# Attention phase: the key and query halves of the rotary and high/low split pipeline are separated and reordered across the vector, gpsimd and tensor engines

A Trainium2 kernel in raw Bass, reviewed for correctness before it was run.

## The reference

~~~python
import numpy as np
import jax
import jax.numpy as jnp
def _softmax(x, axis=-1):
    return jax.nn.softmax(x, axis=axis)
def _gelu(x):
    return jax.nn.gelu(x, approximate=True)
def _silu(x):
    return jax.nn.silu(x)
def _sigmoid(x):
    return jax.nn.sigmoid(x)
def _layernorm(x, axis=-1, eps=1e-05):
    m = jnp.mean(x, axis=axis, keepdims=True)
    v = jnp.var(x, axis=axis, keepdims=True)
    return (x - m) / jnp.sqrt(v + eps)
def _scatter_add(tgt, idx, src, axis=0):
    return tgt.at[idx].add(src)
def _segment_sum(src, seg, n):
    return jax.ops.segment_sum(src, seg, n)
kernel_name = 'mk_flamingo_gated_d2_seqx_r4_65e72b'
def setup_inputs(seed: int=0):
    np.random.seed(seed)
    _w = jnp.asarray
    def _rec_inputs():
        import jax
        import jax.numpy as jnp
        _rk = jax.random.key(seed)
        x = -0.000125 + 0.9999 * jax.random.normal(jax.random.fold_in(_rk, 1), (16, 256, 256), jnp.float32)
        _lenS = 256 - jax.random.randint(jax.random.fold_in(_rk, 7), (16,), 0, max(1, 256 // 4) + 1, jnp.int32)
        _lenS2 = 256 - jax.random.randint(jax.random.fold_in(_rk, 8), (16,), 0, max(1, 256 // 4) + 1, jnp.int32)
        _ctx_1024P = jax.random.normal(jax.random.fold_in(_rk, 11), (16, 16, 256), jnp.float32)
        _ctx_1024c = jax.random.dirichlet(jax.random.fold_in(_rk, 511), 0.3 * jnp.ones((16,), jnp.float32), (16, 256))
        _ctx_1024t = jnp.einsum('bsk,bkd->bsd', _ctx_1024c, _ctx_1024P)
        _ctx_1024t = _ctx_1024t * jax.lax.rsqrt(jnp.mean(jnp.square(_ctx_1024t)) + 1e-12) * 0.953939
        ctx_1024 = -1.52775e-05 + 0.999936 * (_ctx_1024t + 0.3 * jax.random.normal(jax.random.fold_in(_rk, 611), (16, 256, 256), jnp.float32))
        _g = jax.random.normal(jax.random.fold_in(_rk, 9001), (2, 2), jnp.float32)
        _g = jnp.sign(_g) * jnp.maximum(jnp.abs(_g), 1.0) + (_g == 0) * 1.0
        g_xattn = _g[0]
        g_ffn = _g[1]
        return (x, ctx_1024, g_xattn, g_ffn)
    x, ctx_1024, g_xattn, g_ffn = _rec_inputs()
    def _L0_xattn_setup():
        import jax, jax.numpy as jnp
        import numpy as np
        DECAY = 0.9
        key = jax.random.key(seed)
        k1, k2, k3 = jax.random.split(key, 3)
        B, S, D = (8, 1024, 256)
        q = jax.random.normal(k1, (B, S, D), dtype=jnp.float32)
        k = jax.random.normal(k2, (B, S, D), dtype=jnp.float32)
        v = jax.random.normal(k3, (B, S, D), dtype=jnp.float32)
        return {'q': q, 'k': k, 'v': v}
    _L0_xattn_all = _L0_xattn_setup()
    _L0_xattn_in = {k: v for k, v in _L0_xattn_all.items() if k in ()}
    del _L0_xattn_all
    def _L0_ffn_setup():
        import jax, jax.numpy as jnp
        import numpy as np
        BLOCK = 16
        _GRID = jnp.array([0.0, 0.5, 1.0, 1.5, 2.0, 3.0, 4.0, 6.0], dtype=jnp.float32)
        _MID = jnp.array([0.25, 0.75, 1.25, 1.75, 2.5, 3.5, 5.0], dtype=jnp.float32)
        def fp4_quant_dequant(x):
            shape = x.shape
            xb = x.reshape(shape[:-1] + (shape[-1] // BLOCK, BLOCK))
            scale = jnp.max(jnp.abs(xb), axis=-1, keepdims=True) / 6.0
            scale = jnp.maximum(scale, jnp.float32(1e-12))
            xn = xb / scale
            idx = jnp.searchsorted(_MID, jnp.abs(xn))
            q = _GRID[idx] * jnp.sign(xn) * scale
            return q.reshape(shape)
        def fp4_linear(x, w):
            xq = fp4_quant_dequant(x)
            wq = fp4_quant_dequant(w)
            return jnp.einsum('bsk,nk->bsn', xq, wq)
        key = jax.random.key(seed)
        k1, k2, k3, k4 = jax.random.split(key, 4)
        H, I = (256, 704)
        x = jax.random.normal(k1, (4, 1024, H), dtype=jnp.float32)
        w_gate = jax.random.normal(k2, (I, H), dtype=jnp.float32) * 0.02
        w_up = jax.random.normal(k3, (I, H), dtype=jnp.float32) * 0.02
        w_down = jax.random.normal(k4, (H, I), dtype=jnp.float32) * 0.02
        return {'x': x, 'w_gate': w_gate, 'w_up': w_up, 'w_down': w_down}
    _L0_ffn_all = _L0_ffn_setup()
    _L0_ffn_in = {k: v for k, v in _L0_ffn_all.items() if k in ('w_gate', 'w_up', 'w_down')}
    del _L0_ffn_all
    def _L1_xattn_setup():
        import jax, jax.numpy as jnp
        import numpy as np
        ROPE_BASE = 10000.0
        def rotate_half(x):
            d = x.shape[-1] // 2
            return jnp.concatenate([-x[..., d:], x[..., :d]], axis=-1)
        def rope_cos_sin(seq_len, head_dim, dtype=jnp.float32):
            inv_freq = 1.0 / ROPE_BASE ** (jnp.arange(0, head_dim, 2, dtype=jnp.float32) / head_dim)
            t = jnp.arange(seq_len, dtype=jnp.float32)
            freqs = jnp.outer(t, inv_freq)
            emb = jnp.concatenate([freqs, freqs], axis=-1)
            return (jnp.cos(emb).astype(dtype), jnp.sin(emb).astype(dtype))
        def alibi_slopes(num_heads):
            return jnp.asarray([2.0 ** (-8.0 * i / num_heads) for i in range(1, num_heads + 1)], dtype=jnp.float32)
        key = jax.random.key(seed)
        k1, k2, k3 = jax.random.split(key, 3)
        B, T, H = (2, 512, 256)
        return {'q': jax.random.normal(k1, (B, T, H), dtype=jnp.float32), 'k': jax.random.normal(k2, (B, T, H), dtype=jnp.float32), 'v': jax.random.normal(k3, (B, T, H), dtype=jnp.float32), 'num_heads': 16}
    _L1_xattn_all = _L1_xattn_setup()
    _L1_xattn_in = {k: v for k, v in _L1_xattn_all.items() if k in ()}
    del _L1_xattn_all
    def _L1_ffn_setup():
        import jax, jax.numpy as jnp
        import numpy as np
        B, S, N_EMBD = (4, 1024, 256)
        HIDDEN = 4 * N_EMBD
        M_BITS_FC = 3
        M_BITS_PROJ = 3
        BLOCK_K = 32
        def block_quant(v, m_bits, bk):
            *lead, K = v.shape
            vb = v.reshape(*lead, K // bk, bk)
            amax = jnp.max(jnp.abs(vb), axis=-1, keepdims=True)
            tiny = jnp.asarray(2.0 ** (-126), v.dtype)
            e = jnp.floor(jnp.log2(jnp.maximum(amax, tiny)))
            scale = jnp.exp2(e - m_bits)
            q = jnp.round(vb / scale) * scale
            q = vb + jax.lax.stop_gradient(q - vb)
            return q.reshape(v.shape)
        def lowprec_linear(x, w, b, m_bits, bk):
            xq = block_quant(x, m_bits, bk)
            wq = block_quant(w, m_bits, bk)
            return jnp.einsum('bsk,nk->bsn', xq, wq) + b
        key = jax.random.key(seed)
        k0, k1, k2 = jax.random.split(key, 3)
        x = jax.random.normal(k0, (B, S, N_EMBD), jnp.float32)
        w_fc = jax.random.normal(k1, (HIDDEN, N_EMBD), jnp.float32) * (1.0 / np.sqrt(N_EMBD))
        b_fc = jnp.zeros((HIDDEN,), jnp.float32)
        w_proj = jax.random.normal(k2, (N_EMBD, HIDDEN), jnp.float32) * (1.0 / np.sqrt(HIDDEN))
        b_proj = jnp.zeros((N_EMBD,), jnp.float32)
        return {'x': x, 'w_fc': w_fc, 'b_fc': b_fc, 'w_proj': w_proj, 'b_proj': b_proj}
    _L1_ffn_all = _L1_ffn_setup()
    _L1_ffn_in = {k: v for k, v in _L1_ffn_all.items() if k in ('w_fc', 'b_fc', 'w_proj', 'b_proj')}
    del _L1_ffn_all
    return {'x': x, 'ctx_1024': ctx_1024, 'g_xattn': g_xattn, 'g_ffn': g_ffn, 'L0_ffn_w_gate': _L0_ffn_in['w_gate'], 'L0_ffn_w_up': _L0_ffn_in['w_up'], 'L0_ffn_w_down': _L0_ffn_in['w_down'], 'L1_ffn_w_fc': _L1_ffn_in['w_fc'], 'L1_ffn_b_fc': _L1_ffn_in['b_fc'], 'L1_ffn_w_proj': _L1_ffn_in['w_proj'], 'L1_ffn_b_proj': _L1_ffn_in['b_proj']}
def reference(x, ctx_1024, g_xattn, g_ffn, L0_ffn_w_gate, L0_ffn_w_up, L0_ffn_w_down, L1_ffn_w_fc, L1_ffn_b_fc, L1_ffn_w_proj, L1_ffn_b_proj):
    import jax
    import jax.numpy as jnp
    def _L0_xattn_ref(q, k, v):
        import jax, jax.numpy as jnp
        import numpy as np
        DECAY = 0.9
        kv = jnp.swapaxes(k * v, 0, 1)
        def step(r, kv_t):
            r = DECAY * r + kv_t
            return (r, r)
        r0 = jnp.zeros(q.shape[:1] + q.shape[2:], dtype=q.dtype)
        _, rs = jax.lax.scan(step, r0, kv)
        return q * jnp.swapaxes(rs, 0, 1)
    def _L0_ffn_ref(x, w_gate, w_up, w_down):
        import jax, jax.numpy as jnp
        import numpy as np
        BLOCK = 16
        _GRID = jnp.array([0.0, 0.5, 1.0, 1.5, 2.0, 3.0, 4.0, 6.0], dtype=jnp.float32)
        _MID = jnp.array([0.25, 0.75, 1.25, 1.75, 2.5, 3.5, 5.0], dtype=jnp.float32)
        def fp4_quant_dequant(x):
            shape = x.shape
            xb = x.reshape(shape[:-1] + (shape[-1] // BLOCK, BLOCK))
            scale = jnp.max(jnp.abs(xb), axis=-1, keepdims=True) / 6.0
            scale = jnp.maximum(scale, jnp.float32(1e-12))
            xn = xb / scale
            idx = jnp.searchsorted(_MID, jnp.abs(xn))
            q = _GRID[idx] * jnp.sign(xn) * scale
            return q.reshape(shape)
        def fp4_linear(x, w):
            xq = fp4_quant_dequant(x)
            wq = fp4_quant_dequant(w)
            return jnp.einsum('bsk,nk->bsn', xq, wq)
        gate = fp4_linear(x, w_gate)
        y = fp4_linear(x, w_up)
        h = jax.nn.silu(gate) * y
        return fp4_linear(h, w_down)
    def _L1_xattn_ref(q, k, v, num_heads):
        import jax, jax.numpy as jnp
        import numpy as np
        ROPE_BASE = 10000.0
        def rotate_half(x):
            d = x.shape[-1] // 2
            return jnp.concatenate([-x[..., d:], x[..., :d]], axis=-1)
        def rope_cos_sin(seq_len, head_dim, dtype=jnp.float32):
            inv_freq = 1.0 / ROPE_BASE ** (jnp.arange(0, head_dim, 2, dtype=jnp.float32) / head_dim)
            t = jnp.arange(seq_len, dtype=jnp.float32)
            freqs = jnp.outer(t, inv_freq)
            emb = jnp.concatenate([freqs, freqs], axis=-1)
            return (jnp.cos(emb).astype(dtype), jnp.sin(emb).astype(dtype))
        def alibi_slopes(num_heads):
            return jnp.asarray([2.0 ** (-8.0 * i / num_heads) for i in range(1, num_heads + 1)], dtype=jnp.float32)
        B, T, H = q.shape
        nh = num_heads
        hd = H // nh
        q = q.reshape(B, T, nh, hd)
        k = k.reshape(B, T, nh, hd)
        v = v.reshape(B, T, nh, hd)
        cos, sin = rope_cos_sin(T, hd, q.dtype)
        cos = cos[None, :, None, :]
        sin = sin[None, :, None, :]
        q = q * cos + rotate_half(q) * sin
        k = k * cos + rotate_half(k) * sin
        rel = jnp.arange(T)[None, :] - jnp.arange(T)[:, None]
        bias = alibi_slopes(nh)[:, None, None] * rel.astype(q.dtype)
        scale = 1.0 / jnp.sqrt(jnp.asarray(hd, dtype=q.dtype))
        scores = jnp.einsum('bqhd,bkhd->bhqk', q, k) * scale + bias[None]
        attn = jax.nn.softmax(scores, axis=-1)
        out = jnp.einsum('bhqk,bkhd->bqhd', attn, v)
        return out.reshape(B, T, H)
    def _L1_ffn_ref(x, w_fc, b_fc, w_proj, b_proj):
        import jax, jax.numpy as jnp
        import numpy as np
        B, S, N_EMBD = (4, 1024, 256)
        HIDDEN = 4 * N_EMBD
        M_BITS_FC = 3
        M_BITS_PROJ = 3
        BLOCK_K = 32
        def block_quant(v, m_bits, bk):
            *lead, K = v.shape
            vb = v.reshape(*lead, K // bk, bk)
            amax = jnp.max(jnp.abs(vb), axis=-1, keepdims=True)
            tiny = jnp.asarray(2.0 ** (-126), v.dtype)
            e = jnp.floor(jnp.log2(jnp.maximum(amax, tiny)))
            scale = jnp.exp2(e - m_bits)
            q = jnp.round(vb / scale) * scale
            q = vb + jax.lax.stop_gradient(q - vb)
            return q.reshape(v.shape)
        def lowprec_linear(x, w, b, m_bits, bk):
            xq = block_quant(x, m_bits, bk)
            wq = block_quant(w, m_bits, bk)
            return jnp.einsum('bsk,nk->bsn', xq, wq) + b
        h = lowprec_linear(x, w_fc, b_fc, M_BITS_FC, BLOCK_K)
        h = jax.nn.gelu(h, approximate=False)
        return lowprec_linear(h, w_proj, b_proj, M_BITS_PROJ, BLOCK_K)
    x = x + jnp.tanh(g_xattn[0]) * _L0_xattn_ref(_layernorm(x, axis=-1), ctx_1024, ctx_1024)
    x = x + jnp.tanh(g_ffn[0]) * _L0_ffn_ref(_layernorm(x, axis=-1), L0_ffn_w_gate, L0_ffn_w_up, L0_ffn_w_down)
    x = x + jnp.tanh(g_xattn[1]) * _L1_xattn_ref(_layernorm(x, axis=-1), ctx_1024, ctx_1024, 16)
    x = x + jnp.tanh(g_ffn[1]) * _L1_ffn_ref(_layernorm(x, axis=-1), L1_ffn_w_fc, L1_ffn_b_fc, L1_ffn_w_proj, L1_ffn_b_proj)
    return x
_drawn_inputs = setup_inputs
def setup_inputs(seed=0):
    import zlib
    import numpy as np
    out = dict(_drawn_inputs(seed))
    spreads = {'g_ffn': (-1.0, 0.6), 'L1_ffn_b_fc': (0.0, 2.0), 'L1_ffn_b_proj': (0.0, 0.8)}
    factors = {'L0_ffn_w_gate': 8.0, 'L0_ffn_w_up': 8.0, 'L0_ffn_w_down': 8.0}
    for name, (base, spread) in spreads.items():
        noise = np.random.default_rng([zlib.crc32(name.encode()), seed]).standard_normal(out[name].shape)
        drawn = base * np.exp(spread * noise) if base else spread * noise
        out[name] = jnp.asarray(drawn.astype(out[name].dtype))
    for name, factor in factors.items():
        out[name] = (out[name] * factor).astype(out[name].dtype)
    return out
~~~

## The kernel before

This version passed the check below.

Parts that the change does not touch are left out, as marked.

~~~python
from contextlib import ExitStack
import numpy as np
import concourse.bass as bass
from concourse import mybir
F32 = mybir.dt.float32
F32R = mybir.dt.float32r
BF16 = mybir.dt.bfloat16
I32 = mybir.dt.int32
U16 = mybir.dt.uint16
ALU = mybir.AluOpType
ACT = mybir.ActivationFunctionType
X = mybir.AxisListType.X
P = 128
B, T, D = 16, 256, 256
C = T // P
KD = D // P
I0 = 704
HALF = I0 // 2
I1 = 1024
QB0, QB1 = 16, 32
KH0 = (I0 + P - 1) // P
LAST0 = I0 - (KH0 - 1) * P
KH1 = I1 // P
NH = 16
HD = D // NH
PAIRS = NH // 2
SLOT = 64
R_LO, R_HI2, R_BIAS, R_MAX = HD, 2 * HD, 3 * HD, 3 * HD + 2
EPS = 1e-5
DECAY = 0.9
FP4_MAGIC = 1.5 * 2.0 ** 22
BFP_MAGIC = 1.5 * 2.0 ** 20
TINY = 2.0 ** -126
# ... lines 34 to 55 left out
def build(nc, x, ctx_1024, g_xattn, g_ffn, w_gate_up, w_down, w_fc, b_fc, w_proj, b_proj,
# ... lines 57 to 60 left out
    with ExitStack() as keep:
        def sb(name, shape, dt, scope=keep):
            return scope.enter_context(nc.sbuf_tensor(name, shape, dt))
# ... lines 64 to 87 left out
        else:
            with nc.semaphore("dbg") as dbg, nc.Block() as block:
# ... lines 90 to 94 left out
def build_setup(nc, g_xattn, g_ffn, w_gate_up, w_down, w_fc, b_fc, w_proj, b_proj, ident,
# ... lines 96 to 98 left out
    with ExitStack() as ctx:
        def sb(name, shape, dt):
            return ctx.enter_context(nc.sbuf_tensor(name, shape, dt))
        def sem(name):
            return ctx.enter_context(nc.semaphore(name))
# ... lines 104 to 118 left out
        turned = ctx.enter_context(nc.psum_tensor("turned", [P, 4, 512], F32))
# ... lines 120 to 186 left out
        def _(dve):
# ... lines 188 to 196 left out
            for n, (w, width) in enumerate(((w1, N1 * D), (w2, C * I0))):
# ... lines 198 to 210 left out
                nc.vector.tensor_tensor(blocks, codes[:, 0:width].rearrange("p (b e) -> p b e", e=QB0),
                                        amax[:, 0:nb].unsqueeze(2).to_broadcast([P, nb, QB0]), ALU.mult).then_inc(w_ready, 1)
                dve.wait_ge(w_ready, n + 1)
            for n, (w, wq, width) in enumerate(((w3, w3q, I1 // P * D), (w4, w4q, C * I1))):
# ... lines 215 to 222 left out
                nc.vector.tensor_tensor(wq[:, 0:width].rearrange("p (b e) -> p b e", e=QB1), blocks, magic_b,
                                        ALU.subtract).then_inc(w_ready, 1)
                dve.wait_ge(w_ready, 3 + n)
            dve.wait_ge(bias_loaded, 32)
# ... lines 227 to 232 left out
V_IN = ["x_stats0", "x_stats1", "x_aggr0", "x_aggr1", "x_var", "x_norm0", "x_norm1", "x_mix",
        "y_stats0", "y_stats1", "y_aggr0", "y_aggr1", "y_var", "y_norm0", "y_norm1",
        "y_amax", "y_scale", "y_rinv", "y_pow2", "y_magic", "y_up", "y_codes"]
G_IN = ["x_rstd", "x_sum", "y_rstd", "y_scaled", "y_deq"]
V_HID = ["mul0", "mul1", "mul2", "mul3", "amax", "scale", "rinv", "pow2", "magic", "up", "codes"]
G_HID = ["scaled", "deq"]
def build_layer0(nc, x_v, ctx_v, xres, ctx_res, gates, idf, neg_half, w1t, w2t, dec, tiles):
    with ExitStack() as ctx:
        def sb(name, shape, dt):
            return ctx.enter_context(nc.sbuf_tensor(name, shape, dt))
        def psum(name, shape, dt=F32):
            return ctx.enter_context(nc.psum_tensor(name, shape, dt))
        def sem(name):
            return ctx.enter_context(nc.semaphore(name))
# ... lines 247 to 377 left out
        def _(act):
# ... lines 379 to 417 left out
            hidden_out(Batch(B // 2 - 1, 1))
        @block.gpsimd
        def _(pool):
            def rstd_of(b, ln, name, var_step):
                pool.wait_ge(v_in, upto(V_IN, b, var_step))
                nc.gpsimd.tensor_tensor(rstd[:, b.par, ln], var[:, b.par, ln], neg_half[:, :], ALU.pow).then_inc(g_in, 1)
            def input_a(b):
                rstd_of(b, 0, "x_rstd", "x_var")
                pool.wait_ge(v_in, upto(V_IN, b, "x_mix"))
                nc.gpsimd.tensor_tensor(tiles(xres, b), tiles(xres, b), mix[:, b.par], ALU.add).then_inc(g_in, 1)
                rstd_of(b, 1, "y_rstd", "y_var")
                pool.wait_ge(v_in, upto(V_IN, b, "y_rinv"))
                nc.gpsimd.tensor_tensor(
                    ys[:, b.par].rearrange("p c (q e) -> p (c q) e", e=QB0),
                    yn[:, b.par].rearrange("p c (q e) -> p (c q) e", e=QB0),
                    yrinv[:, b.par].unsqueeze(2).to_broadcast([P, C * D // QB0, QB0]), ALU.mult).then_inc(g_in, 1)
            def input_b(b):
                pool.wait_ge(v_in, upto(V_IN, b, "y_codes"))
                if b.shifted(-2):
                    pool.wait_ge(t_yt, b.shifted(-2).count(1, 1))
                nc.gpsimd.tensor_tensor(
                    yq[:, b.par].rearrange("p c (q e) -> p (c q) e", e=QB0),
                    ycode[:, b.par].rearrange("p (q e) -> p q e", e=QB0),
                    yscale[:, b.par].unsqueeze(2).to_broadcast([P, C * D // QB0, QB0]), ALU.mult).then_inc(g_in, 1)
            def blocks(t, b):
                return t[:, b.par].rearrange("p (q e) -> p q e", e=QB0)
            def hidden_a(b):
                pool.wait_ge(v_hid, upto(V_HID, b, "rinv"))
                nc.gpsimd.tensor_tensor(blocks(hs, b), blocks(h, b),
                                        hrinv[:, b.par].unsqueeze(2).to_broadcast([P, C * I0 // QB0, QB0]),
                                        ALU.mult).then_inc(g_hid, 1)
            def hidden_b(b):
                pool.wait_ge(v_hid, upto(V_HID, b, "codes"))
                if b.shifted(-2):
                    pool.wait_ge(t_ht, b.shifted(-2).count(4, 4))
                nc.gpsimd.tensor_tensor(blocks(hq, b), blocks(hcode, b),
                                        hscale[:, b.par].unsqueeze(2).to_broadcast([P, C * I0 // QB0, QB0]),
                                        ALU.mult).then_inc(g_hid, 1)
            def body(b):
                if b.shifted(1):
# ... lines 458 to 463 left out
            input_b(Batch(0, 0))
            over_batches(pool, body)
        @block.vector
        def _(dve):
            def stats_of(b, ln, name):
# ... lines 469 to 475 left out
                dve.wait_ge(v_in, upto(V_IN, b, f"{name}_aggr1"))
                nc.vector.tensor_scalar(var[:, p, ln], mv[:, p, ln, :, 1], EPS, None, ALU.add).then_inc(v_in, 1)
            def norm(b, ln, name, to):
                dve.wait_ge(g_in, upto(G_IN, b, f"{name}_rstd"))
                for c in range(C):
                    nc.vector.tensor_scalar(to[:, b.par, c, :], tiles(xres, b)[:, c, :], mv[:, b.par, ln, c, 0:1],
                                            rstd[:, b.par, ln, c:c + 1], ALU.subtract, ALU.mult).then_inc(v_in, 1)
            def input_a(b):
                dve.wait_ge(loaded[b.par], b.j * 32 + 32)
# ... lines 485 to 489 left out
                nc.vector.scalar_tensor_tensor(mix[:, b.par].rearrange("p c d -> p (c d)"),
                                               ps_r[:, :, :].rearrange("p c d -> p (c d)"), gates[:, 0:1],
                                               xn[:, b.par].rearrange("p c d -> p (c d)"), ALU.mult, ALU.mult).then_inc(v_in, 1)
            def input_b(b):
                dve.wait_ge(g_in, upto(G_IN, b, "x_sum"))
                dve.sem_inc(alone, 1)
                stats_of(b, 1, "y")
            def input_c(b):
# ... lines 498 to 501 left out
                dve.wait_ge(v_in, upto(V_IN, b, "y_amax"))
                nc.vector.tensor_scalar(yscale[:, b.par], yscale[:, b.par], 1.0 / 6.0, 1e-12, ALU.mult, ALU.max).then_inc(v_in, 1)
                dve.wait_ge(v_in, upto(V_IN, b, "y_scale"))
                nc.vector.reciprocal(yrinv[:, b.par], yscale[:, b.par]).then_inc(v_in, 1)
            def input_d(b):
# ... lines 507 to 510 left out
                dve.wait_ge(v_in, upto(V_IN, b, "y_pow2"))
                nc.vector.tensor_scalar(ymag[:, :], ypow[:, :], 1.0, FP4_MAGIC, ALU.max, ALU.mult).then_inc(v_in, 1)
                dve.wait_ge(v_in, upto(V_IN, b, "y_magic"))
                nc.vector.tensor_tensor(yup[:, :], flat, ymag[:, :], ALU.add).then_inc(v_in, 1)
                dve.wait_ge(v_in, upto(V_IN, b, "y_up"))
                nc.vector.tensor_tensor(ycode[:, b.par], yup[:, :], ymag[:, :], ALU.subtract).then_inc(v_in, 1)
            def multiply(b, u):
                c, half = u // 2, u % 2
                dve.wait_ge(a_silu, b.count(4, u + 1))
                at = c * I0 + half * HALF
                nc.vector.tensor_tensor(h[:, b.par, at:at + HALF], sg[:, u, :], ps_gu[:, 2 * (u % 2) + 1, 0:HALF],
                                        ALU.mult).then_inc(v_hid, 1)
            def hidden_a(b):
                dve.wait_ge(v_hid, upto(V_HID, b, "mul3"))
                nc.vector.tensor_reduce(hscale[:, b.par], h[:, b.par].rearrange("p (q e) -> p q e", e=QB0), X, ALU.max,
                                        apply_absolute_value=True).then_inc(v_hid, 1)
                dve.wait_ge(v_hid, upto(V_HID, b, "amax"))
                nc.vector.tensor_scalar(hscale[:, b.par], hscale[:, b.par], 1.0 / 6.0, 1e-12, ALU.mult, ALU.max).then_inc(v_hid, 1)
                dve.wait_ge(v_hid, upto(V_HID, b, "scale"))
                nc.vector.reciprocal(hrinv[:, b.par], hscale[:, b.par]).then_inc(v_hid, 1)
            def hidden_b(b):
# ... lines 532 to 534 left out
                dve.wait_ge(v_hid, upto(V_HID, b, "pow2"))
                nc.vector.tensor_scalar(hmag[:, :], hpow[:, :], 1.0, FP4_MAGIC, ALU.max, ALU.mult).then_inc(v_hid, 1)
                dve.wait_ge(v_hid, upto(V_HID, b, "magic"))
                nc.vector.tensor_tensor(hup[:, :], hs[:, b.par], hmag[:, :], ALU.add).then_inc(v_hid, 1)
                dve.wait_ge(v_hid, upto(V_HID, b, "up"))
                nc.vector.tensor_tensor(hcode[:, b.par], hup[:, :], hmag[:, :], ALU.subtract).then_inc(v_hid, 1)
            def add_ffn(b):
                dve.wait_ge(t_o, b.count(4, 4))
                nc.vector.scalar_tensor_tensor(tiles(xres, b), ps_o[:, :, :], gates[:, 2:3], tiles(xres, b),
                                               ALU.mult, ALU.add).then_inc(v_out, 1)
            def body(b):
                nxt = b.shifted(1)
                if nxt:
                    input_a(nxt)
                multiply(b, 0)
                multiply(b, 1)
                if nxt:
                    input_b(nxt)
                multiply(b, 2)
                if nxt:
                    input_c(nxt)
                multiply(b, 3)
                hidden_a(b)
                if nxt:
                    input_d(nxt)
                hidden_b(b)
                if b.shifted(-1):
                    add_ffn(b.shifted(-1))
            first = Batch(0, 0)
            input_a(first)
            input_b(first)
            input_c(first)
            input_d(first)
            over_batches(dve, body)
            add_ffn(Batch(B // 2 - 1, 1))
            dve.wait_ge(v_out, B)
V_QK = ["stats0", "stats1", "aggr0", "aggr1", "var", "rstd4", "norm0", "norm1", "rope", "q_hi", "k_hi"]
G_QK = ["rstd", "k_cos", "k_sin", "q_cos", "q_sin", "q_lo", "k_lo"]
V_OUT = ["recip0", "recip1", "share0", "share1", "add"]
TG = 8
MU = 16
SU = 16
PG = 8
def build_attention(nc, rope_cos, rope_sin, alibi, xres, ctx_res, gates, idf, neg_half, tiles):
    with ExitStack() as ctx:
        def sb(name, shape, dt):
            return ctx.enter_context(nc.sbuf_tensor(name, shape, dt))
        def psum(name, shape, dt=F32):
            return ctx.enter_context(nc.psum_tensor(name, shape, dt))
        def sem(name):
            return ctx.enter_context(nc.semaphore(name))
        cos = sb("cos", [P, C * D], F32)
        sin = sb("sin", [P, C * D], F32)
        bias = sb("bias", [P, C * NH], F32)
        bias_hi = sb("bias_hi", [P, C * NH], F32R)
        bias_lo = sb("bias_lo", [P, C * NH], F32)
        stats = sb("a_stats", [P, 2, C, 6], F32)
        mv = sb("a_mv", [P, 2, C, 2], F32)
        var = sb("a_var", [P, 2, C], F32)
        rstd = sb("a_rstd", [P, 2, C], F32)
        rstd4 = sb("a_rstd4", [P, 2, C], F32)
        qn = sb("qn", [P, C, D], F32)
        part_cos = sb("part_cos", [P, 2, C * D], F32)
        part_sin = sb("part_sin", [P, 2, C * D], F32)
        roped = sb("roped", [P, 2, C * D], F32)
        stack = sb("stack", [P, 2, 2, C, NH, SLOT], F32)
        stack_t = [sb(f"stack_t{p}", [P, 2, PAIRS, T], F32R) for p in range(2)]
        maxima = sb("maxima", [P, 2, C, NH], F32)
        neg_max_t = sb("neg_max_t", [NH, 2, T], F32R)
        v_aug = sb("v_aug", [P, 2, C, NH, 2 * HD], F32)
        probs = sb("probs", [P, 8, 2, T], F32)
        pv_t = sb("pv_t", [P, 4, T], F32)
# ... lines 607 to 613 left out
        v_aug_laid = sem("v_aug_laid_out")
        v_qk, g_qk, v_max, v_out = sem("v_qk"), sem("g_qk"), sem("v_max"), sem("a_v_out")
        t_t, t_m, t_s, t_pv, t_out, t_mt = (sem(f"a_{n}") for n in ("t_t", "t_m", "t_s", "t_pv", "t_out", "t_mt"))
        a_v, a_t, a_exp, a_pv, a_mt = (sem(f"a_{n}") for n in ("a_v", "a_t", "a_exp", "a_pv", "a_mt"))
        max_row = [sem("even_max_rows"), sem("odd_max_rows")]
        alone = sem("a_waits_alone")
        block = ctx.enter_context(nc.Block())
        first, last = Batch(0, 0), Batch(B // 2 - 1, 1)
        @block.sync
        def _(sp):
            sp.dma_start(cos[:, :], rope_cos).then_inc(tables, 16)
            sp.dma_start(sin[:, :], rope_sin).then_inc(tables, 16)
            sp.dma_start(bias[:, :], alibi).then_inc(tables, 16)
            def place_max(b):
                sp.wait_ge(a_mt, b.count(1, 1))
                for half in range(2):
                    row = half * SLOT + R_MAX
                    sp.dma_start(stack_t[b.par][row:row + 1, 0, :, :].bitcast(F32),
                                 neg_max_t[half:NH:2, b.par, :].bitcast(F32)).then_inc(max_row[b.par], 16)
            over_batches(sp, place_max)
            for s in max_row:
                sp.wait_ge(s, 32 * (B // 2))
        @block.tensor
        def _(pe):
            def turn(b, g):
                if g == 0:
                    pe.wait_ge(g_qk, upto(G_QK, b, "k_lo"))
                    pe.wait_ge(v_qk, upto(V_QK, b, "k_hi"))
                if g >= 2:
                    pe.wait_ge(a_t, b.count(TG, g - 1))
                elif b.shifted(-1):
                    pe.wait_ge(a_t, b.shifted(-1).count(TG, TG + g - 1))
                which = g % 2
                for n in range(2):
                    pair = 2 * (g // 2) + n
                    for c in range(C):
                        ins = nc.tensor.transpose(
                            ps_t[:, g % 2, (n * C + c) * P:(n * C + c + 1) * P],
                            stack[:, b.par, which, c, 2 * pair:2 * pair + 2, :].rearrange("p h s -> p (h s)"), idf[:, :])
                ins.then_inc(t_t, 1)
            def scores_for_max(b, m):
                quad, c, half = m // 4, m // 2 % 2, m % 2
                rows = slice(half * SLOT, (half + 1) * SLOT)
                pe.wait_ge(a_t, b.count(TG, 2 * quad + 2))
                if m == 0 and b.shifted(-1):
                    pe.wait_ge(a_mt, b.shifted(-1).count(1, 1))
                if m >= 2:
                    pe.wait_ge(v_max, b.count(MU, m - 1))
                elif b.shifted(-1):
                    pe.wait_ge(v_max, b.shifted(-1).count(MU, MU + m - 1))
                for n in range(2):
                    pair = 2 * quad + n
# ... lines 666 to 708 left out
            def body(b):
                nxt = b.shifted(1)
                for g in range(6):
                    if g == 2 and b.shifted(-1):
                        turn_out(b.shifted(-1))
                    if nxt:
# ... lines 715 to 721 left out
                for m in range(MU):
                    if nxt:
                        scores_for_max(nxt, m)
                    if m % 8 != 7:
                        scores(b, u)
                        u += 1
                        if u % 2 == 0 and u >= 4:
                            times_v(b, (u - 4) // 2)
                times_v(b, PG - 1)
# ... lines 731 to 740 left out
        def _(act):
            def v_of(b):
                if b.shifted(-2):
                    act.wait_ge(t_pv, b.shifted(-2).count(PG, PG))
                elif b.i == 0:
                    act.wait_ge(v_aug_laid, 1)
                nc.scalar.copy(v_aug[:, b.par, :, :, 0:HD].rearrange("p c h d -> p (c h) d"),
                               tiles(ctx_res, b).rearrange("p c (h d) -> p (c h) d", d=HD)).then_inc(a_v, 1)
            def turned(b, g):
                act.wait_ge(t_t, b.count(TG, g + 1))
                if g == 0 and b.shifted(-2):
                    act.wait_ge(t_s, b.shifted(-2).count(SU, SU))
                pair = 2 * (g // 2)
# ... lines 754 to 772 left out
            def body(b):
# ... lines 774 to 776 left out
                        turned(nxt, g)
                for u in range(2):
                    exponent(b, u)
                    if nxt:
                        turned(nxt, 6 + u)
                for u in range(2, SU):
                    exponent(b, u)
                    if u % 4 == 2 and u >= 6:
                        pv_out(b, (u - 6) // 4)
                    if u == 8 and nxt:
                        v_of(nxt)
                pv_out(b, 3)
                if nxt:
                    max_out(nxt)
            v_of(first)
            for g in range(TG):
                turned(first, g)
            max_out(first)
            over_batches(act, body)
        @block.gpsimd
        def _(pool):
            nc.gpsimd.memset(v_aug[:, :, :, :, :].rearrange("p a c h s -> p (a c h) s")[:, :, HD + 1:2 * HD], 0.0)
            nc.gpsimd.memset(v_aug[:, :, :, :, :].rearrange("p a c h s -> p (a c h) s")[:, :, HD:HD + 1], 1.0).then_inc(v_aug_laid, 1)
            pool.wait_ge(tables, 48)
            def qk(b):
                kb = tiles(ctx_res, b).rearrange("p c d -> p (c d)")
                qb = qn[:, :, :].rearrange("p c d -> p (c d)")
                pool.wait_ge(v_qk, upto(V_QK, b, "var"))
                nc.gpsimd.tensor_tensor(rstd[:, b.par], var[:, b.par], neg_half[:, :], ALU.pow).then_inc(g_qk, 1)
                nc.gpsimd.tensor_tensor(part_cos[:, 1, :], kb, cos[:, :], ALU.mult).then_inc(g_qk, 1)
                nc.gpsimd.tensor_tensor(part_sin[:, 1, :], kb, sin[:, :], ALU.mult).then_inc(g_qk, 1)
                pool.wait_ge(v_qk, upto(V_QK, b, "norm1"))
                nc.gpsimd.tensor_tensor(part_cos[:, 0, :], qb, cos[:, :], ALU.mult).then_inc(g_qk, 1)
                nc.gpsimd.tensor_tensor(part_sin[:, 0, :], qb, sin[:, :], ALU.mult).then_inc(g_qk, 1)
            def low_parts(b):
                pool.wait_ge(v_qk, upto(V_QK, b, "k_hi"))
                for which, lo, hi in ((0, HD, 0), (1, R_HI2, 0)):
                    s = stack[:, b.par, which].rearrange("p c h s -> p (c h) s")
                    nc.gpsimd.tensor_tensor(s[:, :, lo:lo + HD], roped[:, which, :].rearrange("p (h d) -> p h d", d=HD),
                                            s[:, :, hi:hi + HD], ALU.subtract).then_inc(g_qk, 1)
            def body(b):
                if b.shifted(2):
                    qk(b.shifted(2))
                    low_parts(b.shifted(2))
            for b in (first, Batch(0, 1)):
                qk(b)
                low_parts(b)
            over_batches(pool, body)
        @block.vector
        def _(dve):
            slots = stack[:, :, :, :, :, :]
            nc.vector.memset(slots[:, :, :, :, :, R_BIAS:SLOT].rearrange("p a w c h s -> p (a w c h) s"), 0.0).then_inc(laid, 1)
            dve.wait_ge(tables, 48)
            nc.vector.tensor_copy(bias_hi[:, :], bias[:, :]).then_inc(laid, 1)
            dve.wait_ge(laid, 2)
            nc.vector.tensor_tensor(bias_lo[:, :], bias[:, :], bias_hi[:, :].bitcast(F32), ALU.subtract).then_inc(laid, 1)
            dve.wait_ge(laid, 3)
            for p in range(2):
                q_s = slots[:, p, 0].rearrange("p c h s -> p (c h) s")
                k_s = slots[:, p, 1].rearrange("p c h s -> p (c h) s")
                nc.vector.memset(q_s[:, :, R_BIAS:R_BIAS + 2], 1.0).then_inc(laid, 1)
                nc.vector.tensor_copy(k_s[:, :, R_BIAS:R_BIAS + 1], bias_hi[:, :].bitcast(F32).unsqueeze(2)).then_inc(laid, 1)
                nc.vector.tensor_copy(k_s[:, :, R_BIAS + 1:R_BIAS + 2], bias_lo[:, :].unsqueeze(2)).then_inc(laid, 1)
                nc.vector.memset(k_s[:, :, R_MAX:R_MAX + 1], 1.0).then_inc(laid, 1)
            def qk_a(b):
                p = b.par
                for c in range(C):
                    nc.vector.bn_stats(stats[:, p, c, :], tiles(xres, b)[:, c, :]).then_inc(v_qk, 1)
                for c in range(C):
                    dve.wait_ge(v_qk, upto(V_QK, b, f"stats{c}"))
                    dve.sem_inc(alone, 1)
                    nc.vector.bn_aggr(mv[:, p, c, :], stats[:, p, c, :]).then_inc(v_qk, 1)
                dve.wait_ge(v_qk, upto(V_QK, b, "aggr1"))
                nc.vector.tensor_scalar(var[:, p], mv[:, p, :, 1], EPS, None, ALU.add).then_inc(v_qk, 1)
            def qk_norm(b):
                p = b.par
                dve.wait_ge(g_qk, upto(G_QK, b, "rstd"))
                nc.vector.tensor_scalar(rstd4[:, p], rstd[:, p], HD ** -0.5, None, ALU.mult).then_inc(v_qk, 1)
                dve.wait_ge(v_qk, upto(V_QK, b, "rstd4"))
                for c in range(C):
                    nc.vector.tensor_scalar(qn[:, c, :], tiles(xres, b)[:, c, :], mv[:, p, c, 0:1],
                                            rstd4[:, p, c:c + 1], ALU.subtract, ALU.mult).then_inc(v_qk, 1)
            def halves(t):
                return t[:, :, :].rearrange("p w (h a d) -> p (w h) a d", a=2, d=HD // 2)
            def rope(b):
                dve.wait_ge(g_qk, upto(G_QK, b, "q_sin"))
                nc.vector.tensor_tensor(halves(roped), halves(part_cos), halves(part_sin)[:, :, ::-1, :], ALU.add).then_inc(v_qk, 1)
            def high_part(b, which):
                step = (R_HI2, HD)[which]
                dve.wait_ge(v_qk, upto(V_QK, b, "rope"))
                if b.shifted(-2):
                    dve.wait_ge(t_t, b.shifted(-2).count(TG, TG))
                else:
                    dve.wait_ge(laid, 11)
                s = stack[:, b.par, which].rearrange("p c h s -> p (c h) s")[:, :, 0:2 * step]
                nc.vector.tensor_copy(
                    s.rearrange("p h (two s) -> p h two s", two=2)[:, :, :, 0:HD].bitcast(F32R),
                    roped[:, which, :].rearrange("p (h d) -> p h d", d=HD).unsqueeze(2).to_broadcast([P, C * NH, 2, HD]),
                ).then_inc(v_qk, 1)
            def row_max(b, m):
                quad, c, half = m // 4, m // 2 % 2, m % 2
                dve.wait_ge(t_m, b.count(MU, m + 1))
                if m == 0 and b.shifted(-2):
                    dve.wait_ge(t_mt, b.shifted(-2).count(1, 1))
                nc.vector.tensor_reduce(maxima[:, b.par, c, 4 * quad + half:4 * quad + half + 3:2], ps_m[:, half], X,
                                        ALU.max).then_inc(v_max, 1)
            def add_attention(b):
                for c in range(C):
                    bank = ps_pv[:, c, :].rearrange("p (h s) -> p h s", s=2 * HD)
                    dve.wait_ge(t_out, b.count(2, c + 1))
                    nc.vector.reciprocal(denom[:, c, :], bank[:, :, HD]).then_inc(v_out, 1)
                for c in range(C):
                    bank = ps_pv[:, c, :].rearrange("p (h s) -> p h s", s=2 * HD)
                    dve.wait_ge(v_out, upto(V_OUT, b, f"recip{c}"))
                    nc.vector.tensor_tensor(attn[:, c, :].rearrange("p (h d) -> p h d", d=HD), bank[:, :, 0:HD],
                                            denom[:, c, :].unsqueeze(2).to_broadcast([P, NH, HD]), ALU.mult).then_inc(v_out, 1)
                dve.wait_ge(v_out, upto(V_OUT, b, "share1"))
                nc.vector.scalar_tensor_tensor(tiles(xres, b).rearrange("p c d -> p (c d)"), attn[:, :, :].rearrange("p c d -> p (c d)"),
                                               gates[:, 1:2], tiles(xres, b).rearrange("p c d -> p (c d)"),
                                               ALU.mult, ALU.add).then_inc(v_out, 1)
            def body(b):
                if b.shifted(2):
                    qk_a(b.shifted(2))
                if b.shifted(-1):
                    add_attention(b.shifted(-1))
                if b.shifted(2):
                    qk_norm(b.shifted(2))
                for m in range(MU):
                    if b.shifted(1):
                        row_max(b.shifted(1), m)
                    if b.shifted(2) and m == 3:
                        rope(b.shifted(2))
                    if b.shifted(2) and m in (6, 9):
                        high_part(b.shifted(2), (m - 6) // 3)
            for b in (first, Batch(0, 1)):
                qk_a(b)
                qk_norm(b)
                rope(b)
                high_part(b, 0)
                high_part(b, 1)
            for m in range(MU):
                row_max(first, m)
            over_batches(dve, body)
            add_attention(last)
            dve.wait_ge(v_out, len(V_OUT) * B)
V_IN1 = ["stats0", "stats1", "aggr0", "aggr1", "var", "norm0", "norm1", "amax", "pow2", "magic", "up", "codes"]
V_HID1 = ["amax", "pow2", "magic", "codes0"]
G_HID1 = ["up", "codes1"]
def build_layer1_ffn(nc, out_v, xres, gates, idb, neg_half, w_fc_t, w_proj_t, bias3, ones3, tiles):
    with ExitStack() as ctx:
        def sb(name, shape, dt):
            return ctx.enter_context(nc.sbuf_tensor(name, shape, dt))
        def psum(name, shape, dt=F32):
            return ctx.enter_context(nc.psum_tensor(name, shape, dt))
        def sem(name):
            return ctx.enter_context(nc.semaphore(name))
        NB, NBH = C * D // QB1, C * I1 // QB1
        stats = sb("f_stats", [P, 2, C, 6], F32)
        mv = sb("f_mv", [P, 2, C, 2], F32)
        var = sb("f_var", [P, 2, C], F32)
        rstd = sb("f_rstd", [P, 2, C], F32)
        xn = sb("f_xn", [P, 2, C * D], F32)
        xup = sb("f_xup", [P, C * D], F32)
        xmag = sb("f_xmag", [P, NB], F32)
# ... lines 941 to 958 left out
        def codes(engine, b, c):
            n = NBH // C
            return engine.tensor_tensor(
                hcode[:, b.par, c].rearrange("p (q e) -> p q e", e=QB1),
                hup[:, b.par, c * I1:(c + 1) * I1].rearrange("p (q e) -> p q e", e=QB1),
                hmag[:, b.par, c * n:(c + 1) * n].unsqueeze(2).to_broadcast([P, n, QB1]), ALU.subtract)
        block = ctx.enter_context(nc.Block())
        first, last = Batch(0, 0), Batch(B // 2 - 1, 1)
# ... lines 967 to 979 left out
        def _(pe):
# ... lines 981 to 1013 left out
            def proj(b, c):
                if c == 0 and b.shifted(-1):
                    pe.wait_ge(v_y, b.shifted(-1).count(1, 1))
                nc.tensor.matmul(ps_o[:, c, :], ones3[:, :], bias3[:, I1:I1 + D], start=True, stop=False)
# ... lines 1018 to 1037 left out
        def _(act):
# ... lines 1039 to 1044 left out
            def gelu(b):
                for u in range(4):
                    act.wait_ge(t_fc, b.count(4, u + 1))
                    if u == 0 and b.shifted(-2):
                        act.wait_ge(g_hid, upto(G_HID1, b.shifted(-2), "up"))
                    nc.scalar.activation(h[:, b.par, u * 512:(u + 1) * 512], ps_fc[:, u, :], ACT.Gelu).then_inc(a_gelu, 1)
# ... lines 1051 to 1062 left out
            hidden_out(last)
        @block.gpsimd
        def _(pool):
            def input_rstd(b):
                pool.wait_ge(v_in, upto(V_IN1, b, "var"))
                nc.gpsimd.tensor_tensor(rstd[:, b.par], var[:, b.par], neg_half[:, :], ALU.pow).then_inc(g_in, 1)
            def hidden_up(b):
                pool.wait_ge(v_hid, upto(V_HID1, b, "magic"))
                nc.gpsimd.tensor_tensor(hup[:, b.par].rearrange("p (q e) -> p q e", e=QB1),
                                        h[:, b.par].rearrange("p (q e) -> p q e", e=QB1),
                                        hmag[:, b.par].unsqueeze(2).to_broadcast([P, NBH, QB1]), ALU.add).then_inc(g_hid, 1)
                pool.wait_ge(g_hid, upto(G_HID1, b, "up"))
                if b.shifted(-2):
                    pool.wait_ge(t_h, b.shifted(-2).count(C, C))
                codes(nc.gpsimd, b, 1).then_inc(g_hid, 1)
            def body(b):
                if b.shifted(1):
                    input_rstd(b.shifted(1))
                hidden_up(b)
            input_rstd(first)
            over_batches(pool, body)
        @block.vector
        def _(dve):
            def input_a(b):
# ... lines 1087 to 1089 left out
                for c in range(C):
                    dve.wait_ge(v_in, upto(V_IN1, b, f"stats{c}"))
                    dve.sem_inc(alone, 1)
                    nc.vector.bn_aggr(mv[:, p, c, :], stats[:, p, c, :]).then_inc(v_in, 1)
                dve.wait_ge(v_in, upto(V_IN1, b, "aggr1"))
                nc.vector.tensor_scalar(var[:, p], mv[:, p, :, 1], EPS, None, ALU.add).then_inc(v_in, 1)
            def input_b(b):
                p = b.par
                dve.wait_ge(g_in, b.count(1, 1))
                for c in range(C):
                    nc.vector.tensor_scalar(xn[:, p, c * D:(c + 1) * D], tiles(xres, b)[:, c, :], mv[:, p, c, 0:1],
                                            rstd[:, p, c:c + 1], ALU.subtract, ALU.mult).then_inc(v_in, 1)
                blocks = xn[:, p].rearrange("p (q e) -> p q e", e=QB1)
                magic = xmag[:, :].unsqueeze(2).to_broadcast([P, NB, QB1])
                dve.wait_ge(v_in, upto(V_IN1, b, "norm1"))
                nc.vector.tensor_reduce(xmag[:, :], blocks, X, ALU.max, apply_absolute_value=True).then_inc(v_in, 1)
                dve.wait_ge(v_in, upto(V_IN1, b, "amax"))
                nc.vector.tensor_scalar(xmag[:, :].bitcast(I32), xmag[:, :].bitcast(I32), 0x7F800000, None,
                                        ALU.bitwise_and).then_inc(v_in, 1)
                dve.wait_ge(v_in, upto(V_IN1, b, "pow2"))
                nc.vector.tensor_scalar(xmag[:, :], xmag[:, :], TINY, BFP_MAGIC, ALU.max, ALU.mult).then_inc(v_in, 1)
                dve.wait_ge(v_in, upto(V_IN1, b, "magic"))
                nc.vector.tensor_tensor(xup[:, :].rearrange("p (q e) -> p q e", e=QB1), blocks, magic, ALU.add).then_inc(v_in, 1)
                dve.wait_ge(v_in, upto(V_IN1, b, "up"))
                if b.shifted(-2):
                    dve.wait_ge(t_x, b.shifted(-2).count(1, 1))
                nc.vector.tensor_tensor(xcode[:, p].rearrange("p c (q e) -> p (c q) e", e=QB1),
                                        xup[:, :].rearrange("p (q e) -> p q e", e=QB1), magic, ALU.subtract).then_inc(v_in, 1)
            def hidden_a(b):
                p = b.par
# ... lines 1120 to 1125 left out
                dve.wait_ge(v_hid, upto(V_HID1, b, "pow2"))
                nc.vector.tensor_scalar(hmag[:, p], hmag[:, p], TINY, BFP_MAGIC, ALU.max, ALU.mult).then_inc(v_hid, 1)
            def hidden_b(b):
                dve.wait_ge(g_hid, upto(G_HID1, b, "up"))
# ... lines 1130 to 1132 left out
            def add_ffn(b):
# ... lines 1134 to 1136 left out
                nc.vector.scalar_tensor_tensor(y[:, b.par], ps_o[:, :, :], gates[:, 3:4], tiles(xres, b),
                                               ALU.mult, ALU.add).then_inc(v_y, 1)
            def body(b):
                if b.shifted(1):
# ... lines 1141 to 1153 left out
def constants():
# ... lines 1155 to 1164 left out
    cos_t, sin_t = (np.tile(a, (1, NH)).reshape(C, P, D).transpose(1, 0, 2).reshape(P, C * D).astype(f32) for a in per_head)
# ... lines 1166 to 1171 left out
def kernel(x, ctx_1024, g_xattn, g_ffn, L0_ffn_w_gate, L0_ffn_w_up, L0_ffn_w_down,
# ... lines 1173 to 1184 left out
    args = [nc.dram_tensor(n, a.shape, mybir.dt.from_np(a.dtype), kind="ExternalInput").ap() for n, a in arrays.items()]
    out = nc.dram_tensor("out_x", (B * T, D), F32, kind="ExternalOutput").ap()
# ... lines 1187 to 1190 left out
~~~

## The change

The change splits the joint rotary step of the attention phase into one step for keys and one for queries. Key work needs only the resident context and the tables, so it is issued early and overlaps the query layernorm. Query work follows in the row-max loop. The step lists `V_QK` and `G_QK` are rewritten to match the new issue order, and the tensor engine now waits on one final step, `q_lo`, before it transposes a batch.

~~~diff
--- before.py
+++ after.py
@@ -567,10 +567,10 @@
             input_d(first)
             over_batches(dve, body)
             add_ffn(Batch(B // 2 - 1, 1))
             dve.wait_ge(v_out, B)
-V_QK = ["stats0", "stats1", "aggr0", "aggr1", "var", "rstd4", "norm0", "norm1", "rope", "q_hi", "k_hi"]
-G_QK = ["rstd", "k_cos", "k_sin", "q_cos", "q_sin", "q_lo", "k_lo"]
+V_QK = ["stats0", "stats1", "aggr0", "aggr1", "var", "rope_k", "k_hi", "rstd4", "norm0", "norm1", "rope_q", "q_hi"]
+G_QK = ["k_cos", "k_sin", "rstd", "k_lo", "q_cos", "q_sin", "q_lo"]
 V_OUT = ["recip0", "recip1", "share0", "share1", "add"]
 TG = 8
 MU = 16
 SU = 16
@@ -636,10 +636,9 @@
         @block.tensor
         def _(pe):
             def turn(b, g):
                 if g == 0:
-                    pe.wait_ge(g_qk, upto(G_QK, b, "k_lo"))
-                    pe.wait_ge(v_qk, upto(V_QK, b, "k_hi"))
+                    pe.wait_ge(g_qk, upto(G_QK, b, "q_lo"))
                 if g >= 2:
                     pe.wait_ge(a_t, b.count(TG, g - 1))
                 elif b.shifted(-1):
                     pe.wait_ge(a_t, b.shifted(-1).count(TG, TG + g - 1))
@@ -797,31 +796,31 @@
         def _(pool):
             nc.gpsimd.memset(v_aug[:, :, :, :, :].rearrange("p a c h s -> p (a c h) s")[:, :, HD + 1:2 * HD], 0.0)
             nc.gpsimd.memset(v_aug[:, :, :, :, :].rearrange("p a c h s -> p (a c h) s")[:, :, HD:HD + 1], 1.0).then_inc(v_aug_laid, 1)
             pool.wait_ge(tables, 48)
+            def low_part(b, which):
+                pool.wait_ge(v_qk, upto(V_QK, b, ("q_hi", "k_hi")[which]))
+                lo, hi = ((0, HD), (R_HI2, 0))[which]
+                s = stack[:, b.par, which].rearrange("p c h s -> p (c h) s")
+                nc.gpsimd.tensor_tensor(s[:, :, lo:lo + HD], roped[:, which, :].rearrange("p (h d) -> p h d", d=HD),
+                                        s[:, :, hi:hi + HD], ALU.subtract).then_inc(g_qk, 1)
             def qk(b):
                 kb = tiles(ctx_res, b).rearrange("p c d -> p (c d)")
                 qb = qn[:, :, :].rearrange("p c d -> p (c d)")
+                nc.gpsimd.tensor_tensor(part_cos[:, 1, :], kb, cos[:, :], ALU.mult).then_inc(g_qk, 1)
+                nc.gpsimd.tensor_tensor(part_sin[:, 1, :], kb, sin[:, :], ALU.mult).then_inc(g_qk, 1)
                 pool.wait_ge(v_qk, upto(V_QK, b, "var"))
                 nc.gpsimd.tensor_tensor(rstd[:, b.par], var[:, b.par], neg_half[:, :], ALU.pow).then_inc(g_qk, 1)
-                nc.gpsimd.tensor_tensor(part_cos[:, 1, :], kb, cos[:, :], ALU.mult).then_inc(g_qk, 1)
-                nc.gpsimd.tensor_tensor(part_sin[:, 1, :], kb, sin[:, :], ALU.mult).then_inc(g_qk, 1)
+                low_part(b, 1)
                 pool.wait_ge(v_qk, upto(V_QK, b, "norm1"))
                 nc.gpsimd.tensor_tensor(part_cos[:, 0, :], qb, cos[:, :], ALU.mult).then_inc(g_qk, 1)
                 nc.gpsimd.tensor_tensor(part_sin[:, 0, :], qb, sin[:, :], ALU.mult).then_inc(g_qk, 1)
-            def low_parts(b):
-                pool.wait_ge(v_qk, upto(V_QK, b, "k_hi"))
-                for which, lo, hi in ((0, HD, 0), (1, R_HI2, 0)):
-                    s = stack[:, b.par, which].rearrange("p c h s -> p (c h) s")
-                    nc.gpsimd.tensor_tensor(s[:, :, lo:lo + HD], roped[:, which, :].rearrange("p (h d) -> p h d", d=HD),
-                                            s[:, :, hi:hi + HD], ALU.subtract).then_inc(g_qk, 1)
+                low_part(b, 0)
             def body(b):
                 if b.shifted(2):
                     qk(b.shifted(2))
-                    low_parts(b.shifted(2))
             for b in (first, Batch(0, 1)):
                 qk(b)
-                low_parts(b)
             over_batches(pool, body)
         @block.vector
         def _(dve):
             slots = stack[:, :, :, :, :, :]
@@ -855,16 +854,17 @@
                 dve.wait_ge(v_qk, upto(V_QK, b, "rstd4"))
                 for c in range(C):
                     nc.vector.tensor_scalar(qn[:, c, :], tiles(xres, b)[:, c, :], mv[:, p, c, 0:1],
                                             rstd4[:, p, c:c + 1], ALU.subtract, ALU.mult).then_inc(v_qk, 1)
-            def halves(t):
-                return t[:, :, :].rearrange("p w (h a d) -> p (w h) a d", a=2, d=HD // 2)
-            def rope(b):
-                dve.wait_ge(g_qk, upto(G_QK, b, "q_sin"))
-                nc.vector.tensor_tensor(halves(roped), halves(part_cos), halves(part_sin)[:, :, ::-1, :], ALU.add).then_inc(v_qk, 1)
+            def halves(t, which):
+                return t[:, which, :].rearrange("p (h a d) -> p h a d", a=2, d=HD // 2)
+            def rope(b, which):
+                dve.wait_ge(g_qk, upto(G_QK, b, ("q_sin", "k_sin")[which]))
+                nc.vector.tensor_tensor(halves(roped, which), halves(part_cos, which), halves(part_sin, which)[:, :, ::-1, :],
+                                        ALU.add).then_inc(v_qk, 1)
             def high_part(b, which):
                 step = (R_HI2, HD)[which]
-                dve.wait_ge(v_qk, upto(V_QK, b, "rope"))
+                dve.wait_ge(v_qk, upto(V_QK, b, ("rope_q", "rope_k")[which]))
                 if b.shifted(-2):
                     dve.wait_ge(t_t, b.shifted(-2).count(TG, TG))
                 else:
                     dve.wait_ge(laid, 11)
@@ -894,27 +894,30 @@
                 nc.vector.scalar_tensor_tensor(tiles(xres, b).rearrange("p c d -> p (c d)"), attn[:, :, :].rearrange("p c d -> p (c d)"),
                                                gates[:, 1:2], tiles(xres, b).rearrange("p c d -> p (c d)"),
                                                ALU.mult, ALU.add).then_inc(v_out, 1)
             def body(b):
-                if b.shifted(2):
-                    qk_a(b.shifted(2))
+                nxt2 = b.shifted(2)
+                if nxt2:
+                    qk_a(nxt2)
+                    rope(nxt2, 1)
+                    high_part(nxt2, 1)
+                    qk_norm(nxt2)
                 if b.shifted(-1):
                     add_attention(b.shifted(-1))
-                if b.shifted(2):
-                    qk_norm(b.shifted(2))
                 for m in range(MU):
                     if b.shifted(1):
                         row_max(b.shifted(1), m)
-                    if b.shifted(2) and m == 3:
-                        rope(b.shifted(2))
-                    if b.shifted(2) and m in (6, 9):
-                        high_part(b.shifted(2), (m - 6) // 3)
+                    if nxt2 and m == 5:
+                        rope(nxt2, 0)
+                    if nxt2 and m == 8:
+                        high_part(nxt2, 0)
             for b in (first, Batch(0, 1)):
                 qk_a(b)
+                rope(b, 1)
+                high_part(b, 1)
                 qk_norm(b)
-                rope(b)
+                rope(b, 0)
                 high_part(b, 0)
-                high_part(b, 1)
             for m in range(MU):
                 row_max(first, m)
             over_batches(dve, body)
             add_attention(last)
~~~

## The check

The check is the build for the chip, then a run in the instruction-level simulator with its race detector on. The run must end, and the outputs must be finite and agree with the reference within bounds. The ways it can end:

A. it passes
B. a data race: two accesses to the same memory (SBUF, PSUM or DRAM) that nothing orders, a PSUM bank conflict among them
C. a semaphore race: a wait that different increments can meet, or an increment or clear that is not ordered with a wait and can change what the wait sees
D. deadlock or hang: instructions wait on each other for ever, whether the build finds the cycle, the simulator stops, or the run times out
E. NaN or inf turns up in an output or on the way
F. wrong values: finite, but they differ from the reference by more than the check allows
G. a read of memory that was never written or still holds another tile's data, or an access out of bounds
H. the build refuses the kernel: no space, an operand or instruction that the hardware rules do not allow, or a check of the builder such as low-precision accumulation
I. the chip stops the program with an error

## The review, before the run

**Step lists against issue order.** The vector engine issues stats0, stats1, aggr0, aggr1, var, rope_k, k_hi, rstd4, norm0, norm1, rope_q, q_hi. That is 12 increments and matches `V_QK`, both in the prologue and in `body`, where `rope(nxt2, 0)` runs at m == 5 and `high_part(nxt2, 0)` at m == 8. Gpsimd issues k_cos, k_sin, rstd, k_lo, q_cos, q_sin, q_lo. That is 7 increments and matches `G_QK`.

**`part_cos` / `part_sin`.** The k half for batch b is now written without a wait on `var`. Gpsimd has already waited for `q_hi` of batch b-1, which follows both rope steps of b-1, so the reuse is ordered. Each rope step waits for `k_sin` or `q_sin`. Safe.

**`roped`.** rope_k(b) waits for k_sin(b), which follows k_lo(b-1). rope_q(b) waits for q_sin(b), which follows q_lo(b-1). Safe.

**`qn`, single buffer.** norm(b) sits behind the wait for rstd(b), which gpsimd issues after q_sin(b-1). Safe.

**`stack` reuse and deadlock.** `high_part(nxt2, 1)` now runs at the top of `body` and waits for all 8 turns of batch b. The preceding row_max steps of batch b already needed every turn of b, so this adds no cycle. In the prologue, rope_k waits only for products that depend on tables, and `laid` reaches 3 + 2·4 = 11. Safe.

**Tensor engine wait.** Dropping the `k_hi` wait is covered transitively: q_lo follows gpsimd's wait for q_hi, and q_hi follows k_hi on the vector engine. Safe.

**Shapes.** `t[:, which, :]` rearranges to [P, 32, 2, 8], and the reversed axis stays axis 2. Safe.

**The low parts: the place that deserves the least trust.** The old loop was `for which, lo, hi in ((0, HD, 0), (1, R_HI2, 0))`, which gives lo=16, hi=0 for the query and lo=32, hi=0 for the key. The new line is `lo, hi = ((0, HD), (R_HI2, 0))[which]`. For which=1 this is still 32, 0. For which=0 it gives lo=0, hi=16, so the pair is swapped.

Query high parts go to columns 0:16 and 32:48 (step = R_HI2 = 32). The initial memset covers only 48:64. Columns 16:32 of every query slot were written only by the old q_lo. Now nobody in this phase writes them.

`low_part(b, 0)` reads 16:32 as the "high" part and overwrites 0:16 with `roped - junk`. The transpose then carries both columns into `stack_t`. All 16 batches are affected.

**How it shows.** `stack` sits in scratch that setup and layer 0 used before. Stale bytes there are probably finite; bytes never written would be NaN.

With finite junk J the score is (q−J)·k_hi + J·k_hi + q_hi·k_lo, which cancels in exact arithmetic. It does not cancel once both terms are rounded to F32R.

From the visible sizes, `stack` starts about 19 KB into the scratch, and its even query half lies near 19 to 27 KB. The layer 0 allocation list is not shown, but `ymag` and `yup` may lie in that range.

Those hold about 1.5·2^22 ≈ 6.3e6. The fp32 spacing there is 0.5, so subtracting J destroys most of q, whose elements are about 0.25. Summing products of that size adds errors of order one to the scores. Softmax stays finite, because the row maximum comes from the same operands, but the attention weights are wrong.

NaN would follow if part of that area was never written and the simulator let the read through. A refused read is possible if the simulator tracks ownership of these bytes. A pass would need small junk everywhere.

**Races.** The swapped write still falls after q_hi and before the transpose, so every access is ordered.

A 0.06, B 0.02, C 0.01, D 0.02, E 0.26, F 0.40, G 0.21, H 0.01, I 0.01

Forecast: F.

## The result

The version read memory that it had not written, or went out of bounds.

~~~text
RuntimeError: Attempt to read data for sbuf tensor stack (id: 76) accessed memory that's potentially conflicting with
  - sq (line 242, 
~~~

## The repair

A later version passed the same check. Against the failing version:

~~~diff
--- before.py
+++ after.py
@@ -793,22 +793,22 @@
             max_out(first)
             over_batches(act, body)
         @block.gpsimd
         def _(pool):
             nc.gpsimd.memset(v_aug[:, :, :, :, :].rearrange("p a c h s -> p (a c h) s")[:, :, HD + 1:2 * HD], 0.0)
             nc.gpsimd.memset(v_aug[:, :, :, :, :].rearrange("p a c h s -> p (a c h) s")[:, :, HD:HD + 1], 1.0).then_inc(v_aug_laid, 1)
             pool.wait_ge(tables, 48)
             def low_part(b, which):
                 pool.wait_ge(v_qk, upto(V_QK, b, ("q_hi", "k_hi")[which]))
-                lo, hi = ((0, HD), (R_HI2, 0))[which]
+                lo = (HD, R_HI2)[which]
                 s = stack[:, b.par, which].rearrange("p c h s -> p (c h) s")
                 nc.gpsimd.tensor_tensor(s[:, :, lo:lo + HD], roped[:, which, :].rearrange("p (h d) -> p h d", d=HD),
-                                        s[:, :, hi:hi + HD], ALU.subtract).then_inc(g_qk, 1)
+                                        s[:, :, 0:HD], ALU.subtract).then_inc(g_qk, 1)
             def qk(b):
                 kb = tiles(ctx_res, b).rearrange("p c d -> p (c d)")
                 qb = qn[:, :, :].rearrange("p c d -> p (c d)")
                 nc.gpsimd.tensor_tensor(part_cos[:, 1, :], kb, cos[:, :], ALU.mult).then_inc(g_qk, 1)
                 nc.gpsimd.tensor_tensor(part_sin[:, 1, :], kb, sin[:, :], ALU.mult).then_inc(g_qk, 1)
                 pool.wait_ge(v_qk, upto(V_QK, b, "var"))
                 nc.gpsimd.tensor_tensor(rstd[:, b.par], var[:, b.par], neg_half[:, :], ALU.pow).then_inc(g_qk, 1)
                 low_part(b, 1)
                 pool.wait_ge(v_qk, upto(V_QK, b, "norm1"))
~~~

## Why

The fault is in the rewritten helper `low_part`, in this line:

`lo, hi = ((0, HD), (R_HI2, 0))[which]`

The loop it replaced was `for which, lo, hi in ((0, HD, 0), (1, R_HI2, 0))`. There the tuple (0, HD, 0) means which=0, lo=16, hi=0. In the new table the which=0 entry is (0, HD), so lo=0 and hi=16. The query pair is swapped. The key entry (R_HI2, 0) still gives lo=32, hi=0.

The 64 columns of a query slot show the effect. `high_part` with which=0 uses step R_HI2 = 32 and writes two copies, to columns 0:16 and 32:48. The opening memset covers `R_BIAS:SLOT`, which is 48:64, and the bias setup stays inside that range. Columns 16:32 were filled only by the old query low part. After the change no printed line of this phase writes them.

For the first batch the order is q_hi, then gpsimd's wait for it, then the subtraction. That subtraction reads `s[:, :, hi:hi + HD]`, columns 16:32, as its second operand and writes columns 0:16. It is the first read of those columns, because the tensor engine starts its transposes only after `upto(G_QK, b, "q_lo")`. The transposes would have been the second reader.

The message says that a read of `stack` touched memory "potentially conflicting with" `sq`. It gives line 242 for `sq`. Counting back from the marker "lines 247 to 377", line 242 is the `nc.sbuf_tensor` call inside `sb` of `build_layer0`. So `sq` is a layer 0 SBUF tensor. The attention phase reuses its bytes after that function's `ExitStack` has closed. Attention had not overwritten these bytes, so they still counted as `sq`, and the read was refused before any value was compared.

The repair changes two places, and both belong to the fault. `lo = (HD, R_HI2)[which]` sends the query low part back to 16:32. `s[:, :, 0:HD]` takes the high part from 0:16, which `high_part` has written for both operands. All 64 columns then have a writer before the transpose, and the layout is again high, low, high for the query against high, high, low for the key.

This cures the fault. Zeroing columns 16:32 instead would probably have stopped this refusal, but it would have left the query without its low part once `stack_t` rounds to F32R (not run).

The rest of the change is unrelated. The new step lists, the split rope, the early key work and the dropped `k_hi` wait all stand unaltered in the version that passed.

The message is cut off after the line number of `sq`. The part shown does not name the reading instruction, and any further conflicting tensors are not visible. That the gpsimd subtraction of the first batch made the refused read is deduced from the code order.

## On a chip

Probably yes, though it was not run on a chip: the subtraction and the transposes would take whatever bytes earlier phases left in columns 16:32, and the scores would be damaged. Finite junk J cancels between (q − J) and J in exact arithmetic, but the operands are rounded to F32R in `stack_t`, so the size of the damage depends on J. This rests on the code.

## The review in hindsight

The review named the exact line, the swapped pair, the unwritten columns 16:32 and both readers, but forecast F and gave G 0.21.

The step that went wrong is the weight given to "A refused read is possible if the simulator tracks ownership of these bytes." It was left as a side case near the end, after a longer argument about what finite junk would do to the scores. The question was which failure comes first, and a refused read stops the run before any output is compared.

Its own findings led to G. It had established that nobody in this phase writes those columns, and that `stack` lies in scratch used earlier. In the code, `build_layer0` and `build_attention` each take SBUF tensors in their own `ExitStack`, so attention's scratch can hold bytes of an earlier tensor until it writes them. For F to come first, the simulator had to accept a read of those bytes.

The guess that `ymag` and `yup` lay there was hedged; the message names `sq`. The checks on step lists, reuse and the dropped wait were sound, since the passing version keeps all of that.

## What to carry to other kernels

When a loop over tuples is turned into an indexed table, write out every entry as (operand, destination, source) before and after; here only one of the two entries was swapped. For a tensor that several instructions fill by column ranges, list the writer of each range and make sure that every range is written before the first read. If a range has no writer and the scratch is shared between phases, expect the simulator to refuse an elementwise read such as this subtraction before any value is compared.
